# A change to a kernel

A Trainium2 kernel in raw Bass. Each change is traced through the code before it is run; then its result is given, and at the end why.

## The inputs

The reference program's inputs, by name, type and shape:

~~~text
L0_attn_x: float32 [8, 1024, 256]
L0_attn_w_qkv: float32 [768, 256]
L0_attn_w_proj: float32 [256, 256]
L0_attn_b_proj: float32 [256]
L0_ffn_gate_w: float32 [16, 256]
L0_ffn_gate_b: float32 [16]
L0_ffn_We1: float32 [16, 256, 128]
L0_ffn_be1: float32 [16, 128]
L0_ffn_We2: float32 [16, 128, 256]
L0_ffn_be2: float32 [16, 256]
L0_ffn_We3: float32 [16, 256, 128]
L0_ffn_be3: float32 [16, 128]
L0_ffn_ws1: float32 [256, 256]
L0_ffn_bs1: float32 [256]
L0_ffn_ws2: float32 [256, 256]
L0_ffn_bs2: float32 [256]
L0_ffn_ws3: float32 [256, 256]
L0_ffn_bs3: float32 [256]
~~~

## The kernel

This version passes the check below. Parts that the changes do not touch are left out, as marked.

~~~python
from contextlib import ExitStack
import numpy as np
import concourse.bass as bass
from concourse import mybir
FP32, BF16 = mybir.dt.float32, mybir.dt.bfloat16
I32, U32 = mybir.dt.int32, mybir.dt.uint32
ALU, ACT, AX = mybir.AluOpType, mybir.ActivationFunctionType, mybir.AxisListType
P = 128
BATCHES, SEQ, C = 8, 1024, 256
TOKENS = BATCHES * SEQ
NT = SEQ // P
KC = C // P
E, GROUPS, INTER = 16, 4, 128
PER_GROUP = E // GROUPS
SHARED = 2 * INTER
HALF = SEQ // 2
HEADS, HD = 16, 16
# ... lines 18 to 24 stand in the diff
SPARE_TILES = TILES - 2 * TOKENS // P
XG_ROWS = SPARE + SPARE_TILES * P
TQ = P * 2
BE13, BE2 = 0, E * 2 * INTER
BS2 = BE2 + E * C
BPROJ = BS2 + C
NBIAS = BPROJ + C
LOOPED = (6, 142)
class Names:
    pass
class At:
    def __init__(self, k, q=0, n=4):
        self.k, self.q, self.n = k, q, n
    def __add__(self, d):
        return At(self.k + d, self.q, self.n)
    def times(self, m, d=0):
        if isinstance(self.q, int):
            return m * (self.n * self.q + self.k) + d
        return self.q * (m * self.n) + (m * self.k + d)
    def slot(self, n):
        return self.k % n
    def turn(self, n, m, d=0):
        if isinstance(self.q, int):
            return m * ((self.n * self.q + self.k) // n) + d
        return self.q * (m * (self.n // n)) + (m * (self.k // n) + d)
def wait(eng, sem, count):
    if not isinstance(count, int) or count > 0:
        eng.wait_ge(sem, count)
def apart(eng, passed):
    eng.sem_inc(passed, 1)
class Chain:
    def __init__(self, eng, sem, base=0, passed=None):
        self.eng, self.sem, self.base, self.n, self.passed = eng, sem, base, 0, passed
    def did(self, ins):
        self.n += 1
        ins.then_inc(self.sem, 1)
    def settle(self):
        self.eng.wait_ge(self.sem, self.base + self.n)
        if self.passed is not None:
            apart(self.eng, self.passed)
    def then(self, ins):
        self.did(ins)
        self.settle()
def allocate(nc, ctx):
    m = Names()
    def sb(name, shape, dt=FP32):
        return ctx.enter_context(nc.sbuf_tensor(name, shape, dt))
    m.xres = sb("xres", [P, BATCHES, NT, C])
    m.w13 = sb("w13", [P, E * KC * 2 * INTER])
    m.w2 = sb("w2", [P, E * C])
    m.bias_rows = sb("bias_rows", [P, NBIAS], BF16)
# ... lines 76 to 85 left out
    m.ones3 = sb("ones3", [P, P], BF16)
    m.ones_b = sb("ones_b", [P, P], BF16)
    m.before = sb("before", [P, P], BF16)
    m.rev = sb("rev", [P, E])
    m.earlier = sb("earlier", [P, GROUPS, GROUPS])
    m.region0 = sb("region0", [P, E])
    m.part = sb("part", [P, 1])
    m.tile_no = sb("tile_no", [P, 2])
# ... lines 94 to 96 left out
    m.pad = sb("pad", [P, ROW])
# ... lines 98 to 101 left out
    m.mv = sb("mv", [P, NT, 2])
    m.ve = sb("ve", [P, NT])
    m.rstd = sb("rstd", [P, NT])
    m.mr = sb("mr", [P, NT])
    m.nmr = sb("nmr", [P, NT])
    m.mx = sb("mx", [P, NT])
# ... lines 108 to 116 stand in the diff
    m.pr = sb("pr", [P, NT, E])
    m.sc = sb("sc", [P, NT, E])
    m.ms = sb("ms", [P, NT, E])
    m.e1 = sb("e1", [P, NT, E])
    m.ms2 = sb("ms2", [P, NT, E])
    m.pos = sb("pos", [P, NT, E])
    m.chosen = sb("chosen", [P, 2, NT, E])
# ... lines 124 to 135 left out
    m.weight = sb("weight", [P, 2, NT])
# ... lines 137 to 139 left out
    m.carry = sb("carry", [P, E])
# ... lines 141 to 146 left out
    m.past = sb("past", [P, 2, E])
    m.past_d = sb("past_d", [P, 2, E])
# ... lines 149 to 158 stand in the diff
    m.k_sb = sb("k_sb", [P, 2, C])
    m.v_sb = sb("v_sb", [P, 2, KC, P + 1])
# ... lines 161 to 165 left out
    m.bank = [ctx.enter_context(nc.psum_tensor(f"bank{i}", [P, 512], FP32)) for i in range(8)]
    m.xs = [m.rows[:, h * NT * ROW:(h + 1) * NT * ROW].rearrange("p (i r) -> p i r", i=NT) for h in range(2)]
    m.yl = m.rows[:, 0:2 * NT * C].rearrange("p (k n) -> p k n", k=2)
    m.yl2 = m.w13[:, 0:2 * NT * C].rearrange("p (k n) -> p k n", k=2)
    def part(at, n, width):
        return m.rows[:, at:at + n * width].rearrange("p (n w) -> p n w", n=n)
    m.rin = part(0, 4, ROW)
# ... lines 173 to 177 left out
    m.table = m.xnT[0:1, 0, 0:2 * TQ].bitcast(I32)
    m.gT = m.work[:, 0:2 * HALF].rearrange("p (m n) -> p m n", m=2)
    m.silu = m.work[:, 2 * HALF:4 * HALF].rearrange("p (m n) -> p m n", m=2)
    m.qT = m.work[:, :].rearrange("p (m n) -> p m n", m=2)
    return m
def setup_stage(nc, m, d, sem):
    m.passed = sem("waits_passed")
    made, loaded, split, bounced, zeroed = (sem(n) for n in (
# ... lines 186 to 192 left out
    with nc.Block() as block:
        @block.sync
        def _(sp):
            sp.dma_start(bias_f, d.biases.rearrange("(p f) -> p f", p=P)).then_inc(loaded, 16)
# ... lines 197 to 205 left out
            sp.dma_start(m.bias_rows[0:3, :], d.bias_parts).then_inc(placed, 16)
            sp.wait_ge(placed, 16)
        @block.vector
        def _(dve):
            ch = Chain(dve, chain_s)
            nc.vector.memset(m.bias_rows[:, :].bitcast(U32), 0).then_inc(zeroed, 1)
            dve.wait_ge(loaded, 16)
# ... lines 213 to 224 left out
        def _(pool):
# ... lines 226 to 246 left out
            ch.did(nc.gpsimd.affine_select(out=m.earlier[:], in_=m.earlier[:], compare_op=ALU.is_ge, fill=1.0,
                                           base=0, pattern=[[-1, GROUPS], [1, GROUPS]], channel_multiplier=0))
            hm = m.head_mask[:].rearrange("p (h d) -> p h d", d=HD)
            ch.did(nc.gpsimd.affine_select(out=hm, in_=hm, compare_op=ALU.is_ge, fill=0.0, base=0,
                                           pattern=[[-HD, CH], [0, HD]], channel_multiplier=1))
# ... lines 252 to 258 stand in the diff
            ch.did(nc.gpsimd.affine_select(out=m.head_of[:], in_=m.head_of[:], compare_op=ALU.is_ge, fill=0.0,
# ... lines 260 to 266 stand in the diff
    s.rstd_ready = sem(f"rstd_ready{layer}")
    s.xn_ready = sem(f"xn_ready{layer}")
# ... lines 269 to 271 left out
    s.shift_ready = sem(f"shift_ready{layer}")
# ... lines 273 to 285 left out
    s.pads_ready = sem(f"pads_ready{layer}")
    s.rows_ready = sem(f"rows_ready{layer}")
# ... lines 288 to 293 stand in the diff
        x_in, weights_in = sem("x_in"), sem("ffn_weights_in")
        later_in, spare_out = sem("later_weights_in"), sem("spare_out")
        loads = [(m.gate_w[:], d.gate_w), (m.gate_b[:], d.gate_b), (m.ws1[:], d.ws1), (m.ws3[:], d.ws3),
                 (m.ws2[:], d.ws2), (m.bs1[:], d.bs1), (m.bs3[:], d.bs3)]
    xT_ps, logits_ps, rank_ps = m.bank[0:2], m.bank[2], m.bank[3]
    h1_ps, h3_ps = m.bank[4:6], m.bank[6:8]
    y_ps = [h1_ps[0], h3_ps[0]]
    logits = logits_ps[:, 0:NT * E].rearrange("p (i e) -> p i e", e=E)
    ranks = rank_ps[:, 0:(NT + 1) * E].rearrange("p (i e) -> p i e", e=E)
    def batches(eng, body):
        body(At(0, n=2))
        body(At(1, n=2))
        with eng.Fori(1, BATCHES // 2 - 1) as q:
            body(At(0, q, n=2))
            body(At(1, q, n=2))
        body(At(BATCHES - 2, n=2))
        body(At(BATCHES - 1, n=2))
# ... lines 311 to 320 stand in the diff
                sp.dma_start(dst, src).then_inc(weights_in, 16)
            sp.wait_ge(x_in, 16)
            with sp.Fori(1, BATCHES) as b:
                sp.dma_start(m.xres[:, bass.ds(b, 1), :, :].rearrange("p b j c -> p (b j c)"),
                             xv[bass.ds(b, 1)].rearrange("b p n -> (b p) n")).then_inc(x_in, 16)
                sp.wait_ge(x_in, b * 16 + 16)
                apart(sp, m.passed)
            for dst, src in ((m.w13[:], d.w13), (m.w2[:], d.w2), (m.w_qkv[:], d.w_qkv), (m.w_proj[:], d.w_proj)):
                sp.dma_start(dst, src).then_inc(later_in, 16)
            for i in range(SPARE_TILES):
                sp.dma_start(d.xg[SPARE + i * P:SPARE + (i + 1) * P, :], m.pad[:]).then_inc(spare_out, 16)
# ... lines 332 to 337 stand in the diff
                wait(pe, s.xn_ready, b.times(1, 1))
                for n in range(4):
                    g, c = divmod(n, KC)
                    wait(pe, s.xT_copied, b.times(4, n - 1))
                    for j in range(4):
                        last = nc.tensor.transpose(xT_ps[n % 2][:, j * P:(j + 1) * P],
                                                   m.xs[b.slot(2)][:, 4 * g + j, c * P:(c + 1) * P], m.ident[:])
                    last.then_inc(s.xT_ready, 1)
# ... lines 346 to 352 left out
            def up(b, u):
# ... lines 354 to 384 left out
            transpose(At(0, n=2))
            def body(b):
                gate(b)
# ... lines 388 to 395 stand in the diff
                down(b, 1)
            batches(pe, body)
            pe.wait_ge(s.table_ready, 1)
            for n in range(4):
                last = nc.tensor.matmul(xT_ps[0][:, n * P:(n + 1) * P], m.tabf[:, n:n + 1].to_broadcast([P, P]),
# ... lines 401 to 403 left out
        def _(act):
            def normalise(b):
                wait(act, s.rstd_ready, b.times(1, 1))
                for i in range(NT):
                    last = nc.scalar.activation(
                        m.xs[b.slot(2)][:, i, 0:C], m.xres[:, bass.ds(b.times(1), 1), i, :].rearrange("p b c -> p (b c)"),
                        ACT.Identity, bias=m.nmr[:, i:i + 1], scale=m.rstd[:, i:i + 1])
                last.then_inc(s.xn_ready, 1)
            def copy_xT(b):
                for n in range(4):
                    g, c = divmod(n, KC)
                    wait(act, s.xT_ready, b.times(4, n + 1))
                    nc.scalar.copy(m.xnT[:, c, g * HALF:(g + 1) * HALF], xT_ps[n % 2][:]).then_inc(s.xT_copied, 1)
            def silu(b, u):
                mi = u % 2
                wait(act, s.h1_ready, b.times(4, u + 1))
                nc.scalar.activation(m.silu[:, mi, :], h1_ps[mi][:], ACT.Silu,
                                     bias=m.bs1[:, mi:mi + 1]).then_inc(s.silu_ready, 1)
            def body(b):
                wait(act, s.shift_ready, b.times(1, 1))
# ... lines 424 to 432 stand in the diff
            if layer == 0:
                act.wait_ge(weights_in, 16 * len(loads))
            normalise(At(0, n=2))
            copy_xT(At(0, n=2))
            batches(act, body)
        @block.vector
        def _(dve):
            def stats(b):
                if layer == 0:
                    wait(dve, x_in, b.times(16, 16))
                apart(dve, m.passed)
                for i in range(NT):
                    last = nc.vector.bn_stats(
                        m.stat[:, i, :], m.xres[:, bass.ds(b.times(1), 1), i, :].rearrange("p b c -> p (b c)"))
                return last
            def aggregate():
                for i in range(NT):
                    last = nc.vector.bn_aggr(m.mv[:, i, :], m.stat[:, i, :])
                last.then_inc(s.stats_ready, 1)
            def gated(b, u):
                mi = u % 2
                wait(dve, s.h3_ready, b.times(4, u + 1))
                wait(dve, s.silu_ready, b.times(4, u + 1))
                nc.vector.scalar_tensor_tensor(m.gT[:, mi, :], h3_ps[mi][:], m.bs3[:, mi:mi + 1], m.silu[:, mi, :],
                                               ALU.add, ALU.mult).then_inc(s.gated_ready, 1)
            def add_shared(b, k):
                wait(dve, s.y_ready, b.times(4, k + 1))
# ... lines 460 to 478 stand in the diff
                ch.then(TT(m.lo[:], pairs[:, :, :, 0], pairs[:, :, :, 1], ALU.min))
                ch.did(TT(m.t1[:], m.hi[:, :, 0:1], m.hi[:, :, 1:2], ALU.max))
                ch.did(TT(m.mn[:], m.hi[:, :, 0:1], m.hi[:, :, 1:2], ALU.min))
                ch.then(TT(m.ml[:], m.lo[:, :, 0:1], m.lo[:, :, 1:2], ALU.max))
                ch.then(TT(m.t2[:], m.mn[:], m.ml[:], ALU.max))
                ch.then(TT(m.gs[:], m.t1[:], m.t2[:], ALU.add))
            def group_mask(b, ch):
# ... lines 486 to 490 left out
                ch.then(TT(m.eq[:], m.eq[:], earlier, ALU.mult))
                ch.then(TT(m.gt[:], m.gt[:], m.eq[:], ALU.add))
                ch.then(TR(m.rk[:], m.gt[:], AX.X, ALU.add))
                ch.then(nc.vector.tensor_scalar(m.cap[:], m.rk[:].rearrange("p i g -> p (i g)"), 1.5, -2e38,
                                                ALU.subtract, ALU.mult))
                ch.then(TT(m.ms[:].rearrange("p i (g u) -> p (i g) u", u=PER_GROUP),
# ... lines 497 to 513 stand in the diff
                for k in range(2):
                    last = TT(m.prod[:, k], m.chosen[:, k], m.pr[:], ALU.mult)
                ch.then(last)
                TR(m.weight[:].rearrange("p k i -> p (k i)"), flat, AX.X, ALU.add).then_inc(s.weights_ready, 1)
            def slots(b, ch):
# ... lines 519 to 521 left out
                TT(m.carry[:], m.carry[:], ranks[:, NT, :], ALU.add).then_inc(s.rank_read, 1)
# ... lines 523 to 525 left out
                ch.then(TR(m.slot_f[:].rearrange("p k i -> p (k i)"), m.prod[:].rearrange("p k i e -> p (k i) e"),
                           AX.X, ALU.add))
                nc.vector.tensor_copy(m.slots[:, b.slot(2)], m.slot_f[:]).then_inc(s.slots_ready, 1)
                wait(dve, s.rank_read, b.times(1, 1))
            def body(b):
                ch = Chain(dve, s.route_steps, b.times(ROUTE_STEPS, 1))
# ... lines 532 to 552 stand in the diff
                add_shared(b, 2)
                add_shared(b, 3)
                assert ch.n == ROUTE_STEPS, ch.n
            ch = Chain(dve, s.route_steps)
            if layer == 0:
                dve.wait_ge(weights_in, 16 * len(loads))
            nc.vector.tensor_copy(m.carry[:], m.region0[:])
            ch.then(stats(At(0, n=2)))
            aggregate()
# ... lines 562 to 568 stand in the diff
            ch.then(nc.vector.tensor_copy(m.nt[:], m.cs[:]))
            ch.did(nc.vector.tensor_scalar(m.delta[:], m.nt[:], float(-P), float(REGION), ALU.mult, ALU.add))
            a, b_, step = m.nt, m.inc_a, 1
            while step < E:
                ch.did(nc.vector.tensor_copy(b_[:, 0:step], a[:, 0:step]))
                ch.then(TT(b_[:, step:], a[:, step:], a[:, 0:E - step], ALU.add))
                a, b_, step = b_, (m.inc_b if b_ is m.inc_a else m.inc_a), 2 * step
            inc = a[:].rearrange("p (o e) -> p o e", o=1).to_broadcast([P, 2, E])
            no = m.tile_no[:].rearrange("p (j o) -> p j o", o=1).to_broadcast([P, 2, E])
            ch.then(TT(m.past[:], no, inc, ALU.is_ge))
# ... lines 579 to 591 stand in the diff
                wait(pool, s.stats_ready, b.times(1, 1))
                wait(pool, scattered[b.slot(2)], b.turn(2, 16 * 2 * NT))
                apart(pool, m.passed)
                ch.then(nc.gpsimd.tensor_scalar(m.ve[:], m.mv[:, :, 1], LN_EPS, None, ALU.add))
                ch.then(nc.gpsimd.tensor_tensor(m.rstd[:], m.ve[:], m.minus_half[:], ALU.pow))
                ch.then(nc.gpsimd.tensor_tensor(m.mr[:], m.mv[:, :, 0], m.rstd[:], ALU.mult))
# ... lines 598 to 615 stand in the diff
                    for i in range(NT):
                        nc.gpsimd.indirect_dma_start(
                            out=d.xg, out_offset=bass.IndirectOffsetOnAxis(ap=m.slots[:, b.slot(2), k, i:i + 1], axis=0),
                            in_=xs[:, i, :], in_offset=None).then_inc(scattered[b.slot(2)], 16)
            small = dict(allow_small_or_imprecise_dtypes=True)
# ... lines 621 to 634 stand in the diff
    s.rT_copied = sem(f"rT_copied{layer}")
    s.rh_ready = sem(f"rh_ready{layer}")
# ... lines 637 to 641 left out
    s.ry_scaled = sem(f"ry_scaled{layer}")
    s.rmeta_ready = sem(f"rmeta_ready{layer}")
    s.rmeta_steps = sem(f"rmeta_steps{layer}")
# ... lines 645 to 655 stand in the diff
            step(At(t))
    def real(t):
        return not isinstance(t.q, int) or 0 <= t.k < TILES
    with nc.Block() as block:
        @block.sync
        def _(sp):
            def load(t):
                wait(sp, s.rT_ready, t.times(1, -3))
                wait(sp, s.rmeta_ready, t.times(1, -3))
                apart(sp, m.passed)
                row = sp.value_load(m.table[0:1, bass.ds(t.times(1, TQ), 1)], min_val=0, max_val=XG_ROWS - P)
                sp.dma_start(m.rin[:, t.slot(4), :], d.xg[bass.ds(row, P), :]).then_inc(rows_in[t.slot(4)], 16)
# ... lines 668 to 673 stand in the diff
                    wait(pe, rows_in[a.slot(4)], a.turn(4, 16, 16))
                    wait(pe, s.rT_copied, a.times(1, -1))
                    for c in range(KC):
                        last = nc.tensor.transpose(rT_ps[a.slot(2)][:, c * P:(c + 1) * P],
# ... lines 678 to 692 stand in the diff
                    wait(pe, s.rgated_ready, g.times(1, 1))
                    wait(pe, s.rgT_copied, g.times(1, -1))
                    nc.tensor.transpose(gT_ps[g.slot(2)][:, 0:P], m.rg[:, g.slot(2), :],
# ... lines 696 to 710 stand in the diff
                a = t + 1
                if real(a):
                    wait(act, s.rT_ready, a.times(1, 1))
                    wait(act, s.rh_ready, a.times(1, -1))
                    nc.scalar.copy(m.rT[:, a.slot(2), :], rT_ps[a.slot(2)][:, 0:C]).then_inc(s.rT_copied, 1)
# ... lines 716 to 721 left out
                if real(g):
                    wait(act, s.rgT_ready, g.times(1, 1))
                    wait(act, s.ry_ready, g.times(1, -1))
                    nc.scalar.copy(m.rgT[:, g.slot(2), :], gT_ps[g.slot(2)][:, 0:P]).then_inc(s.rgT_copied, 1)
            steps(act, step)
# ... lines 727 to 738 stand in the diff
                    wait(dve, rows_out[y.slot(4)], y.turn(4, 16))
# ... lines 740 to 763 stand in the diff
                apart(pool, m.passed)
                nc.gpsimd.indirect_dma_start(
# ... lines 766 to 777 stand in the diff
    s = Names()
    s.routed_in = sem("routed_in")
    s.combined = sem("combined")
    s.a_stats_ready = sem("a_stats_ready")
    s.a_rstd_ready = sem("a_rstd_ready")
    s.a_xn_ready = sem("a_xn_ready")
# ... lines 784 to 798 left out
    s.a_rstd_steps = sem("a_rstd_steps")
    s.v_ones = sem("v_ones")
    xT_ps, kv_ps, ctx_ps, q_ps = (m.bank[2 * n:2 * n + 2] for n in range(4))
# ... lines 802 to 805 left out
        body(At(0, n=1))
# ... lines 807 to 809 left out
    def is_last(b):
        return isinstance(b.q, int) and b.k == BATCHES - 1
    with nc.Block() as block:
        @block.sync
        def _(sp):
            yv = d.yt.rearrange("(k b p j) c -> b p k (j c)", k=2, b=BATCHES, p=P)
            def load(b):
                wait(sp, s.combined, b.times(1))
                sp.dma_start(m.yl, yv[bass.ds(b.times(1), 1)].rearrange("b p k n -> (b p) k n")
                             ).then_inc(s.routed_in, 16)
            batches(sp, load)
        @block.tensor
        def _(pe):
            def transpose(b):
                wait(pe, s.a_xn_ready, b.times(1, 1))
                for n in range(4):
                    g, c = divmod(n, KC)
                    wait(pe, s.a_xT_copied, b.times(4, n - 1))
                    for j in range(4):
                        last = nc.tensor.transpose(xT_ps[n % 2][:, j * P:(j + 1) * P],
                                                   xn[:, 4 * g + j, c * P:(c + 1) * P], m.ident[:])
                    last.then_inc(s.a_xT_ready, 1)
# ... lines 832 to 894 left out
                        project(b, i - 2)
            transpose(At(0, n=1))
# ... lines 897 to 915 stand in the diff
                    nc.scalar.activation(m.k_sb[:, i % 2, :], kv_ps[i % 2][:, 0:C], ACT.Relu)
# ... lines 917 to 936 stand in the diff
        def _(dve):
            STEPS = 2 + 2 * NT
            TT = nc.vector.tensor_tensor
            def combine(b, ch):
                x = m.xres[:, bass.ds(b.times(1), 1), :, :].rearrange("p b i c -> p (b i c)")
                wait(dve, s.routed_in, b.times(16, 16))
                ch.then(TT(x, x, m.yl[:, 0, :], ALU.add))
                TT(x, x, m.yl[:, 1, :], ALU.add).then_inc(s.combined, 1)
                wait(dve, s.combined, b.times(1, 1))
                apart(dve, m.passed)
                for i in range(NT):
                    last = nc.vector.bn_stats(
                        m.stat[:, i, :], m.xres[:, bass.ds(b.times(1), 1), i, :].rearrange("p b c -> p (b c)"))
                ch.did(last)
                ch.settle()
                apart(dve, m.passed)
                for i in range(NT):
                    last = nc.vector.bn_aggr(m.mv[:, i, :], m.stat[:, i, :])
                last.then_inc(s.a_stats_ready, 1)
            def mixer(b):
                wait(dve, s.ctx_ready, b.times(NT, NT))
                for c in range(KC):
                    TT(m.mix[:, c, 0:P], ctx_ps[c][:, 0:P], m.head_mask[:], ALU.mult)
                    last = nc.vector.tensor_scalar(m.mix[:, c, P:W], m.head_of[:], ctx_ps[c][:, P:P + 1], None,
                                                   ALU.mult)
                last.then_inc(s.mixer_ready, 1)
            def scale(b, i, ch):
# ... lines 964 to 968 left out
                TT(m.o_sb[:, i % 2, :].rearrange("p (c h d) -> p c h d", c=KC, h=CH),
                   o[:, :, 0:P].rearrange("p c (h d) -> p c h d", h=CH),
                   m.z[:, i % 2].rearrange("p c (h o) -> p c h o", o=1).to_broadcast([P, KC, CH, HD]),
                   ALU.mult).then_inc(s.out_scaled, 1)
            def add(b, i):
                wait(dve, s.proj_ready, b.times(NT, i + 1))
                x = m.xres[:, bass.ds(b.times(1), 1), i, :].rearrange("p b c -> p (b c)")
                TT(x, x, proj_ps[i % 2][:, 0:C], ALU.add).then_inc(s.proj_added, 1)
# ... lines 977 to 986 stand in the diff
                    if i >= 2:
                        add(b, i - 2)
            batches(dve, body)
        @block.gpsimd
        def _(pool):
            def rstd(b):
                ch = Chain(pool, s.a_rstd_steps, b.times(3), m.passed)
                wait(pool, s.a_stats_ready, b.times(1, 1))
                apart(pool, m.passed)
                ch.then(nc.gpsimd.tensor_scalar(m.ve[:], m.mv[:, :, 1], LN_EPS, None, ALU.add))
                ch.then(nc.gpsimd.tensor_tensor(m.rstd[:], m.ve[:], m.minus_half[:], ALU.pow))
                ch.then(nc.gpsimd.tensor_tensor(m.mr[:], m.mv[:, :, 0], m.rstd[:], ALU.mult))
                nc.gpsimd.tensor_scalar(m.nmr[:], m.mr[:], -1.0, None, ALU.mult).then_inc(s.a_rstd_ready, 1)
            batches(pool, rstd)
def final_stage(nc, m, d, sem):
# ... lines 1002 to 1005 left out
        body(At(0, n=2))
        body(At(1, n=2))
# ... lines 1008 to 1010 left out
    with nc.Block() as block:
        @block.sync
        def _(sp):
            yv = d.yt.rearrange("(k b p j) c -> b p k (j c)", k=2, b=BATCHES, p=P)
            def load(b):
                wait(sp, added, b.times(1, -1))
                sp.dma_start(buf[b.slot(2)], yv[bass.ds(b.times(1), 1)].rearrange("b p k n -> (b p) k n")
                             ).then_inc(routed_in[b.slot(2)], 16)
            batches(sp, load)
        @block.vector
        def _(dve):
            def body(b):
                x = m.xres[:, bass.ds(b.times(1), 1), :, :].rearrange("p b i c -> p (b i c)")
                y = buf[b.slot(2)]
                wait(dve, routed_in[b.slot(2)], b.turn(2, 16, 16))
                Chain(dve, steps_s, b.times(1)).then(nc.vector.tensor_tensor(x, x, y[:, 0, :], ALU.add))
                nc.vector.tensor_tensor(x, x, y[:, 1, :], ALU.add).then_inc(added, 1)
            batches(dve, body)
        @block.scalar
        def _(act):
            ov = d.out.rearrange("b (p j) c -> b p (j c)", p=P)
            def store(b):
                wait(act, added, b.times(1, 1))
                act.dma_start(ov[bass.ds(b.times(1), 1)].rearrange("b p n -> (b p) n"),
                              m.xres[:, bass.ds(b.times(1), 1), :, :].rearrange("p b i c -> p (b i c)")
                              ).then_inc(stored, 16)
            batches(act, store)
            act.wait_ge(stored, 16 * BATCHES)
def build(nc, drams):
# ... lines 1040 to 1043 left out
    d.w13 = drams["w13"]
    d.w2 = drams["w2"]
# ... lines 1046 to 1054 left out
    d.xg = nc.dram_tensor("expert_rows", (XG_ROWS, ROW), FP32, kind="Internal").ap()
# ... lines 1056 to 1059 left out
        def sem(name):
            return ctx.enter_context(nc.semaphore(name))
# ... lines 1062 to 1068 left out
def kernel(**inputs):
# ... lines 1070 to 1073 left out
    def chunks(w):
        return w.reshape(-1, P, w.shape[1]).transpose(1, 0, 2)
    w13 = np.concatenate([a[f + "We1"], a[f + "We3"]], axis=2)
    be13 = np.concatenate([a[f + "be1"], a[f + "be3"]], axis=1)
    laid = {
# ... lines 1079 to 1085 stand in the diff
        "ws2": chunks(a[f + "ws2"]),
        "bs1": a[f + "bs1"].reshape(KC, P).T,
        "bs3": a[f + "bs3"].reshape(KC, P).T,
# ... lines 1089 to 1103 left out
~~~

## The check

Each version is built for the chip and then run in the instruction-level simulator with its race detector on. The run must end, and the outputs must be finite and agree with the reference within bounds. A version can fail by a data race, a semaphore race, a deadlock, NaN or inf, wrong values, a read of memory that it has not written, or a refusal by the build. The simulator fills memory that was never written with NaN and refuses most reads of bytes that still belong to an earlier tile.

## Change 1, to the kernel above

~~~diff
--- before.py
+++ after.py
@@ -18,7 +18,7 @@
 CH = P // HD
 LN_EPS = 1e-5
 EPS = float(np.finfo(np.float32).eps)
-ROW = C + 4
+ROW = C + 5
 REGION = TOKENS + P
 TILES = 2 * TOKENS // P + E
 SPARE = E * REGION
@@ -108,9 +108,8 @@
     m.sm = sb("sm", [P, NT])
     m.rs = sb("rs", [P, NT])
     m.m1 = sb("m1", [P, NT])
-    m.r1 = sb("r1", [P, NT])
+    m.rr = sb("rr", [P, 2, NT])
     m.m2 = sb("m2", [P, NT])
-    m.r2 = sb("r2", [P, NT])
     m.tok = sb("tok", [P, NT])
     m.sh = sb("sh", [P, NT, E])
     m.ex = sb("ex", [P, NT, E])
@@ -149,10 +148,10 @@
     m.tabf = sb("tabf", [P, 4])
     m.tabr = sb("tabr", [P, 2])
     m.first = sb("first", [P, 2])
-    m.pad_to = sb("pad_to", [P, E], U32)
+    m.pad_to = sb("pad_to", [P, E], I32)
     m.expert_of = sb("expert_of", [P, TILES])
     m.rf = sb("rf", [P, 4, 2])
-    m.rw2 = sb("rw2", [P, 4, 2])
+    m.rw0 = sb("rw0", [P, 4])
     m.rw = sb("rw", [P, 4])
     m.rdest = sb("rdest", [P, 4], U32)
     m.xn = sb("xn", [P, NT, C])
@@ -252,7 +251,7 @@
             ch.did(nc.gpsimd.affine_select(out=m.head_of[:], in_=m.head_of[:], compare_op=ALU.is_ge, fill=0.0,
                                            base=0, pattern=[[-HD, CH]], channel_multiplier=1))
             ch.did(nc.gpsimd.memset(m.pad[:, C:C + 1], float(2 * TOKENS)))
-            ch.did(nc.gpsimd.memset(m.pad[:, C + 1:C + 2], -1.0))
+            ch.did(nc.gpsimd.memset(m.pad[:, C + 1:C + 3], -1.0))
             ch.settle()
             ch.did(nc.gpsimd.affine_select(out=hm, in_=hm, compare_op=ALU.is_ge, fill=0.0, base=HD - 1,
                                            pattern=[[HD, CH], [0, HD]], channel_multiplier=-1))
@@ -260,7 +259,7 @@
                                            base=HD - 1, pattern=[[HD, CH]], channel_multiplier=-1))
             ch.settle()
 ROUTE_STEPS = 35
-META_STEPS = 7
+META_STEPS = 6
 def ffn_route_stage(nc, m, d, sem, layer):
     s = Names()
     s.stats_ready = sem(f"stats_ready{layer}")
@@ -288,6 +287,7 @@
     s.table_ready = sem(f"table_ready{layer}")
     s.route_steps = sem(f"route_steps{layer}")
     s.meta_steps = sem(f"meta_steps{layer}")
+    s.meta_written = sem(f"meta_written{layer}")
     scattered = [sem(f"scattered{layer}_{h}") for h in range(2)]
     padded = sem(f"padded{layer}")
     if layer == 0:
@@ -311,10 +311,7 @@
     def is_last(b):
         return isinstance(b.q, int) and b.k == BATCHES - 1
     with nc.Block() as block:
-        @block.sync
-        def _(sp):
-            if layer:
-                return
+        def load_all(sp):
             xv = d.x.rearrange("b (p j) c -> b p (j c)", p=P)
             sp.dma_start(m.xres[:, 0, :, :].rearrange("p j c -> p (j c)"), xv[0]).then_inc(x_in, 16)
             for dst, src in loads:
@@ -332,6 +329,17 @@
             sp.wait_ge(weights_in, 16 * len(loads))
             sp.wait_ge(later_in, 64)
             sp.wait_ge(spare_out, 16 * SPARE_TILES)
+        @block.sync
+        def _(sp):
+            if layer == 0:
+                load_all(sp)
+            sp.wait_ge(s.pads_ready, 1)
+            _, starts = nc.values_load_multi_w_load_instructions(
+                m.pad_to[0:1, :], engines=(sp.engine,), min_val=0, max_val=SPARE - P,
+                skip_runtime_bounds_check_because="a region holds a row for every token and a tile more")
+            for start in starts:
+                sp.dma_start(d.xg[bass.ds(start, P), :], m.pad[:]).then_inc(padded, 16)
+            sp.wait_ge(padded, 16 * E)
         @block.tensor
         def _(pe):
             def transpose(b):
@@ -388,8 +396,8 @@
                 up(b, 0)
                 up(b, 1)
                 down(b, 0)
+                up(b, 2)
                 rank(b)
-                up(b, 2)
                 up(b, 3)
                 if not is_last(b):
                     transpose(b + 1)
@@ -424,9 +432,9 @@
                 nc.scalar.activation(m.ex[:], m.sh[:], ACT.Exp).then_inc(s.exp_ready, 1)
                 silu(b, 0)
                 silu(b, 1)
+                silu(b, 2)
                 if not is_last(b):
                     normalise(b + 1)
-                silu(b, 2)
                 silu(b, 3)
                 if not is_last(b):
                     copy_xT(b + 1)
@@ -460,19 +468,19 @@
                 x = m.xres[:, bass.ds(b.times(1), 1), 2 * k:2 * k + 2, :].rearrange("p b t c -> p (b t c)")
                 nc.vector.scalar_tensor_tensor(x, y_ps[k % 2][:], 0.5, x, ALU.mult, ALU.add).then_inc(s.y_added, 1)
             def per_tile(ap):
-                return ap[:].rearrange("p (i o) -> p i o", o=1).to_broadcast([P, NT, E])
+                return ap.rearrange("p (i o) -> p i o", o=1).to_broadcast([P, NT, E])
             def per_expert(ap):
                 return ap[:].rearrange("p (o e) -> p o e", o=1).to_broadcast([P, NT, E])
             TT, TR = nc.vector.tensor_tensor, nc.vector.tensor_reduce
             def scores(b, ch):
                 wait(dve, s.logits_ready, b.times(1, 1))
                 ch.then(TR(m.mx[:], logits, AX.X, ALU.max))
-                TT(m.sh[:], logits, per_tile(m.mx), ALU.subtract).then_inc(s.shift_ready, 1)
+                TT(m.sh[:], logits, per_tile(m.mx[:]), ALU.subtract).then_inc(s.shift_ready, 1)
             def groups(b, ch):
                 wait(dve, s.exp_ready, b.times(1, 1))
                 ch.then(TR(m.sm[:], m.ex[:], AX.X, ALU.add))
                 ch.then(nc.vector.reciprocal(m.rs[:], m.sm[:]))
-                ch.then(TT(m.pr[:], m.ex[:], per_tile(m.rs), ALU.mult))
+                ch.then(TT(m.pr[:], m.ex[:], per_tile(m.rs[:]), ALU.mult))
                 ch.then(TT(m.sc[:], m.pr[:], per_expert(m.gate_b), ALU.add))
                 pairs = m.sc[:].rearrange("p i (g u v) -> p (i g) u v", u=2, v=2)
                 ch.did(TT(m.hi[:], pairs[:, :, :, 0], pairs[:, :, :, 1], ALU.max))
@@ -497,17 +505,17 @@
                            m.sc[:].rearrange("p i (g u) -> p (i g) u", u=PER_GROUP),
                            m.cap[:].rearrange("p (n o) -> p n o", o=1).to_broadcast([P, NT * GROUPS, PER_GROUP]),
                            ALU.min))
-            def choose(ch, scores_ap, best, k, r):
+            def choose(ch, scores_ap, best, k):
                 ch.then(TR(best[:], scores_ap, AX.X, ALU.max))
-                ch.then(TT(m.e1[:], scores_ap, per_tile(best), ALU.is_equal))
+                ch.then(TT(m.e1[:], scores_ap, per_tile(best[:]), ALU.is_equal))
                 ch.then(TT(m.e1[:], m.e1[:], per_expert(m.rev), ALU.mult))
-                ch.then(TR(r[:], m.e1[:], AX.X, ALU.max))
-                ch.then(TT(m.chosen[:, k], per_expert(m.rev), per_tile(r), ALU.is_equal))
+                ch.then(TR(m.rr[:, k], m.e1[:], AX.X, ALU.max))
+                ch.then(TT(m.chosen[:, k], per_expert(m.rev), per_tile(m.rr[:, k]), ALU.is_equal))
             def second(b, ch):
                 ch.then(nc.vector.scalar_tensor_tensor(
                     m.ms2[:].rearrange("p i e -> p (i e)"), m.chosen[:, 0].rearrange("p i e -> p (i e)"), -3e38,
                     m.ms[:].rearrange("p i e -> p (i e)"), ALU.mult, ALU.add))
-                choose(ch, m.ms2[:], m.m2, 1, m.r2)
+                choose(ch, m.ms2[:], m.m2, 1)
                 TT(m.sel[:, 0:NT, :], m.chosen[:, 0], m.chosen[:, 1], ALU.add).then_inc(s.sel_ready, 1)
             def weights(b, ch):
                 flat = m.prod[:].rearrange("p k i e -> p (k i) e")
@@ -532,21 +540,20 @@
                 scores(b, ch)
                 groups(b, ch)
                 gated(b, 0)
+                if is_last(b):
+                    ch.then(nc.vector.tensor_copy(m.first[:], m.tile_no[:]))
+                else:
+                    ch.then(stats(b + 1))
+                    apart(dve, m.passed)
+                    aggregate()
+                gated(b, 1)
                 group_mask(b, ch)
-                choose(ch, m.ms[:], m.m1, 0, m.r1)
-                gated(b, 1)
+                add_shared(b, 0)
+                wait(dve, s.meta_written, b.times(1))
+                choose(ch, m.ms[:], m.m1, 0)
+                add_shared(b, 1)
                 second(b, ch)
                 weights(b, ch)
-                add_shared(b, 0)
-                add_shared(b, 1)
-                if not is_last(b):
-                    last = stats(b + 1)
-                else:
-                    last = nc.vector.tensor_copy(m.first[:], m.tile_no[:])
-                ch.then(last)
-                if not is_last(b):
-                    apart(dve, m.passed)
-                    aggregate()
                 gated(b, 2)
                 slots(b, ch)
                 gated(b, 3)
@@ -562,7 +569,7 @@
             batches(dve, body)
             ch = Chain(dve, s.route_steps, BATCHES * ROUTE_STEPS + 1)
             dve.wait_ge(s.rank_read, BATCHES)
-            ch.did(nc.vector.tensor_scalar(m.pad_to[:], m.carry[:], m.part[:], None, ALU.add))
+            nc.vector.tensor_copy(m.pad_to[:], m.carry[:]).then_inc(s.pads_ready, 1)
             ch.then(TT(m.nt[:], m.carry[:], m.region0[:], ALU.subtract))
             ch.then(nc.vector.tensor_scalar(m.ci[:], m.nt[:], float(P - 1), None, ALU.add))
             ch.then(nc.vector.tensor_scalar(m.cs[:], m.ci[:], 7, None, ALU.arith_shift_right))
@@ -579,13 +586,13 @@
             ch.did(TR(m.tabr[:], m.past[:], AX.X, ALU.add))
             ch.then(TT(m.past_d[:], m.past[:], m.delta[:].rearrange("p (o e) -> p o e", o=1).to_broadcast([P, 2, E]),
                        ALU.mult))
-            ch.did(nc.vector.tensor_scalar(m.tabf[:, 0:2], m.tabr[:], float(E - 1), None, ALU.min))
+            ch.did(nc.vector.tensor_scalar(m.tabf[:, 0:2], m.tabr[:], float(E - 1), float(C), ALU.min, ALU.mult))
             ch.then(TR(m.first[:], m.past_d[:], AX.X, ALU.add))
             nc.vector.scalar_tensor_tensor(m.tabf[:, 2:4], m.tile_no[:], float(P), m.first[:], ALU.mult,
                                            ALU.add).then_inc(s.table_ready, 1)
             dve.wait_ge(s.rows_ready, 1)
             nc.vector.tensor_copy(m.table, xT_ps[0][0:1, :])
-            nc.vector.tensor_copy(m.expert_of[:], xT_ps[0][:, 0:TILES])
+            nc.vector.tensor_scalar(m.expert_of[:], xT_ps[0][:, 0:TILES], 1.0 / C, None, ALU.mult)
         @block.gpsimd
         def _(pool):
             def rstd(b, ch):
@@ -598,18 +605,18 @@
                 nc.gpsimd.tensor_scalar(m.nmr[:], m.mr[:], -1.0, None, ALU.mult).then_inc(s.rstd_ready, 1)
             def body(b):
                 ch = Chain(pool, s.meta_steps, b.times(META_STEPS, 3), m.passed)
+                if not is_last(b):
+                    rstd(b + 1, ch)
                 xs = m.xs[b.slot(2)]
                 wait(pool, s.xn_ready, b.times(1, 1))
                 wait(pool, s.weights_ready, b.times(1, 1))
                 apart(pool, m.passed)
                 ch.did(nc.gpsimd.tensor_copy(xs[:, :, C:C + 1], m.tok[:].rearrange("p (i o) -> p i o", o=1)))
-                ch.did(nc.gpsimd.tensor_scalar(xs[:, :, C + 1:C + 2], m.r1[:].rearrange("p (i o) -> p i o", o=1),
+                ch.did(nc.gpsimd.tensor_scalar(xs[:, :, C + 1:C + 3], m.rr[:].rearrange("p k i -> p i k"),
                                                -1.0, float(E), ALU.mult, ALU.add))
-                ch.then(nc.gpsimd.tensor_scalar(xs[:, :, C + 2:C + 4], m.weight[:].rearrange("p k i -> p i k"),
+                ch.then(nc.gpsimd.tensor_scalar(xs[:, :, C + 3:C + 5], m.weight[:].rearrange("p k i -> p i k"),
                                                 0.5, None, ALU.mult))
-                ch.then(nc.gpsimd.tensor_scalar(m.tok[:], m.tok[:], float(SEQ), None, ALU.add))
-                if not is_last(b):
-                    rstd(b + 1, ch)
+                nc.gpsimd.tensor_scalar(m.tok[:], m.tok[:], float(SEQ), None, ALU.add).then_inc(s.meta_written, 1)
                 wait(pool, s.slots_ready, b.times(1, 1))
                 apart(pool, m.passed)
                 for k in range(2):
@@ -621,14 +628,8 @@
             nc.gpsimd.iota(m.tok[:], [[1, NT]], base=0, channel_multiplier=NT, **small)
             rstd(At(0, n=2), Chain(pool, s.meta_steps, 0, m.passed))
             batches(pool, body)
-            pool.wait_ge(s.route_steps, BATCHES * ROUTE_STEPS + 2)
-            for e in range(E):
-                nc.gpsimd.indirect_dma_start(
-                    out=d.xg, out_offset=bass.IndirectOffsetOnAxis(ap=m.pad_to[:, e:e + 1], axis=0),
-                    in_=m.pad[:], in_offset=None).then_inc(padded, 16)
             for h in range(2):
                 pool.wait_ge(scattered[h], 16 * NT * BATCHES)
-            pool.wait_ge(padded, 16 * E)
 def routed_stage(nc, m, d, sem, layer):
     s = Names()
     s.rT_ready = sem(f"rT_ready{layer}")
@@ -645,11 +646,13 @@
     rows_in = [sem(f"rows_in{layer}_{n}") for n in range(4)]
     rows_out = [sem(f"rows_out{layer}_{n}") for n in range(4)]
     rT_ps, h_ps, gT_ps, y_ps = (m.bank[2 * n:2 * n + 2] for n in range(4))
-    def steps(eng, step):
+    def steps(eng, step, begin=None):
         lo, hi = LOOPED
         for t in range(-1, lo):
             step(At(t))
         with eng.Fori(0, (hi - lo) // 4) as q:
+            if begin:
+                begin(q)
             for r in range(4):
                 step(At(lo + r, q))
         for t in range(hi, TILES + 2):
@@ -668,6 +671,16 @@
             steps(sp, lambda t: load(t) if real(t) else None)
         @block.tensor
         def _(pe):
+            values = []
+            def begin(q):
+                _, loaded = nc.values_load_multi_w_load_instructions(
+                    m.table[0:1, bass.ds(q * 4 + (LOOPED[0] - 2), 6)], engines=(pe.engine,),
+                    min_val=0, max_val=(E - 1) * C, skip_runtime_bounds_check_because="the table's making bounds them")
+                values[:] = loaded
+            def weights_at(t):
+                if not isinstance(t.q, int):
+                    return values[t.k - (LOOPED[0] - 2)]
+                return pe.value_load(m.table[0:1, t.k:t.k + 1], min_val=0, max_val=(E - 1) * C)
             def step(t):
                 a = t + 1
                 if real(a):
@@ -678,15 +691,15 @@
                                                    m.rin[:, a.slot(4), c * P:(c + 1) * P], m.ident[:])
                     last.then_inc(s.rT_ready, 1)
                 if real(t):
-                    e = pe.value_load(m.table[0:1, bass.ds(t.times(1), 1)], min_val=0, max_val=E - 1)
+                    e = weights_at(t)
                     wait(pe, s.rT_copied, t.times(1, 1))
                     wait(pe, s.rgated_ready, t.times(1, -1))
                     h = h_ps[t.slot(2)][:, 0:2 * INTER]
                     for c in range(KC):
                         nc.tensor.matmul(h, m.rT[:, t.slot(2), c * P:(c + 1) * P],
-                                         m.w13[:, bass.ds(e * (KC * 2 * INTER) + c * 2 * INTER, 2 * INTER)],
+                                         m.w13[:, c * E * C:(c + 1) * E * C][:, bass.ds(e, C)],
                                          start=c == 0, stop=False)
-                    nc.tensor.matmul(h, m.ones3[:], m.bias_rows[:, bass.ds(e * (2 * INTER) + BE13, 2 * INTER)],
+                    nc.tensor.matmul(h, m.ones3[:], m.bias_rows[:, BE13:BE13 + E * C][:, bass.ds(e, C)],
                                      start=False, stop=True).then_inc(s.rh_ready, 1)
                 g = t + -1
                 if real(g):
@@ -696,15 +709,15 @@
                                         m.ident[:]).then_inc(s.rgT_ready, 1)
                 y = t + -2
                 if real(y):
-                    e = pe.value_load(m.table[0:1, bass.ds(y.times(1), 1)], min_val=0, max_val=E - 1)
+                    e = weights_at(y)
                     wait(pe, s.rgT_copied, y.times(1, 1))
                     wait(pe, s.ry_scaled, y.times(1, -1))
                     nc.tensor.matmul(y_ps[y.slot(2)][:, 0:C], m.rgT[:, y.slot(2), :],
-                                     m.w2[:, bass.ds(e * C, C)], start=True, stop=False)
+                                     m.w2[:, bass.ds(e, C)], start=True, stop=False)
                     nc.tensor.matmul(y_ps[y.slot(2)][:, 0:C], m.ones3[:],
-                                     m.bias_rows[:, bass.ds(e * C + BE2, C)],
+                                     m.bias_rows[:, BE2:BE2 + E * C][:, bass.ds(e, C)],
                                      start=False, stop=True).then_inc(s.ry_ready, 1)
-            steps(pe, step)
+            steps(pe, step, begin)
         @block.scalar
         def _(act):
             def step(t):
@@ -727,12 +740,26 @@
         @block.vector
         def _(dve):
             def step(t):
+                a, y = t + 1, t + -2
+                n = a.slot(4)
+                r, flag = m.rin[:, n, :], m.rf[:, n, :]
+                ch = Chain(dve, s.rmeta_steps, a.times(2))
+                if real(a):
+                    wait(dve, rows_in[n], a.turn(4, 16, 16))
+                    wait(dve, rows_out[n], a.turn(4, 16))
+                    ch.did(nc.vector.tensor_tensor(flag, r[:, C + 1:C + 3],
+                                                   m.expert_of[:, bass.ds(a.times(1), 1)].to_broadcast([P, 2]),
+                                                   ALU.is_equal))
                 if real(t):
                     wait(dve, s.rsilu_ready, t.times(1, 1))
                     wait(dve, s.rgT_ready, t.times(1, -1))
                     nc.vector.tensor_tensor(m.rg[:, t.slot(2), :], h_ps[t.slot(2)][:, INTER:2 * INTER],
                                             m.rsilu[:, t.slot(2), :], ALU.mult).then_inc(s.rgated_ready, 1)
-                y = t + -2
+                if real(a):
+                    ch.settle()
+                    nc.vector.tensor_scalar(m.rdest[:, n:n + 1], flag[:, 1:2], float(TOKENS), r[:, C:C + 1],
+                                            ALU.mult, ALU.add)
+                    ch.did(nc.vector.tensor_scalar(m.rw0[:, n:n + 1], flag[:, 0:1], r[:, C + 3:C + 4], None, ALU.mult))
                 if real(y):
                     wait(dve, s.ry_ready, y.times(1, 1))
                     wait(dve, s.rmeta_ready, y.times(1, 1))
@@ -740,24 +767,13 @@
                     nc.vector.tensor_scalar(m.ry[:, y.slot(4), :], y_ps[y.slot(2)][:, 0:C],
                                             m.rw[:, y.slot(4):y.slot(4) + 1], None,
                                             ALU.mult).then_inc(s.ry_scaled, 1)
+                if real(a):
+                    ch.settle()
+                    nc.vector.scalar_tensor_tensor(m.rw[:, n:n + 1], flag[:, 1:2], r[:, C + 4:C + 5],
+                                                   m.rw0[:, n:n + 1], ALU.mult, ALU.add).then_inc(s.rmeta_ready, 1)
             steps(dve, step)
         @block.gpsimd
         def _(pool):
-            def meta(t):
-                n = t.slot(4)
-                r = m.rin[:, n, :]
-                ch = Chain(pool, s.rmeta_steps, t.times(5), m.passed)
-                wait(pool, rows_in[n], t.turn(4, 16, 16))
-                wait(pool, s.ry_scaled, t.times(1, -3))
-                wait(pool, rows_out[n], t.turn(4, 16))
-                ch.then(nc.gpsimd.tensor_tensor(m.rf[:, n, 1:2], r[:, C + 1:C + 2],
-                                                m.expert_of[:, bass.ds(t.times(1), 1)], ALU.subtract))
-                ch.then(nc.gpsimd.tensor_scalar(m.rf[:, n, 0:1], m.rf[:, n, 1:2], 0.0, None, ALU.is_equal))
-                ch.then(nc.gpsimd.tensor_scalar(m.rf[:, n, 1:2], m.rf[:, n, 0:1], -1.0, 1.0, ALU.mult, ALU.add))
-                ch.then(nc.gpsimd.tensor_tensor(m.rw2[:, n, :], m.rf[:, n, :], r[:, C + 2:C + 4], ALU.mult))
-                ch.did(nc.gpsimd.tensor_tensor(m.rw[:, n:n + 1], m.rw2[:, n, 0:1], m.rw2[:, n, 1:2], ALU.add))
-                nc.gpsimd.tensor_scalar(m.rdest[:, n:n + 1], m.rf[:, n, 1:2], float(TOKENS), r[:, C:C + 1],
-                                        ALU.mult, ALU.add).then_inc(s.rmeta_ready, 1)
             def scatter(y):
                 wait(pool, s.ry_scaled, y.times(1, 1))
                 wait(pool, s.rmeta_ready, y.times(1, 1))
@@ -766,12 +782,7 @@
                     out=d.yt, out_offset=bass.IndirectOffsetOnAxis(ap=m.rdest[:, y.slot(4):y.slot(4) + 1], axis=0),
                     in_=m.ry[:, y.slot(4), :], in_offset=None,
                     bounds_check=2 * TOKENS - 1, oob_is_err=False).then_inc(rows_out[y.slot(4)], 16)
-            def step(t):
-                if real(t):
-                    meta(t)
-                if real(t + -2):
-                    scatter(t + -2)
-            steps(pool, step)
+            steps(pool, lambda t: scatter(t + -2) if real(t + -2) else None)
             for n in range(4):
                 pool.wait_ge(rows_out[n], 16 * (TILES // 4))
 def attention_stage(nc, m, d, sem):
@@ -897,19 +908,22 @@
             batches(pe, body)
         @block.scalar
         def _(act):
-            def normalise(b):
+            def normalise(b, tiles):
                 wait(act, s.a_rstd_ready, b.times(1, 1))
-                for i in range(NT):
+                for i in tiles:
                     last = nc.scalar.activation(
                         xn[:, i, :], m.xres[:, bass.ds(b.times(1), 1), i, :].rearrange("p b c -> p (b c)"),
                         ACT.Identity, bias=m.nmr[:, i:i + 1], scale=m.rstd[:, i:i + 1])
-                last.then_inc(s.a_xn_ready, 1)
+                if i == NT - 1:
+                    last.then_inc(s.a_xn_ready, 1)
             def copy_xT(b):
                 for n in range(4):
                     g, c = divmod(n, KC)
                     wait(act, s.a_xT_ready, b.times(4, n + 1))
                     nc.scalar.copy(m.xnT[:, c, g * HALF:(g + 1) * HALF], xT_ps[n % 2][:]).then_inc(s.a_xT_copied, 1)
             def body(b):
+                if not is_last(b):
+                    at = dict(zip(range(NT // 2 + 1, NT), (range(0, 3), range(3, 6), range(6, NT))))
                 for i in range(NT):
                     wait(act, s.kv_ready, b.times(NT, i + 1))
                     wait(act, s.ctx_ready, b.times(NT, i - 1))
@@ -917,20 +931,21 @@
                     nc.scalar.copy(m.v_sb[:, i % 2, :, 0:P],
                                    kv_ps[i % 2][:, C:2 * C].rearrange("p (c n) -> p c n", c=KC)
                                    ).then_inc(s.kv_copied, 1)
+                    if not is_last(b) and i in at:
+                        normalise(b + 1, at[i])
                 for n in range(4):
                     g, mi = divmod(n, 2)
                     wait(act, s.q_ready, b.times(4, n + 1))
                     nc.scalar.activation(m.qT[:, mi, g * HALF:(g + 1) * HALF], q_ps[n % 2][:],
                                          ACT.Relu).then_inc(s.q_copied, 1)
                 if not is_last(b):
-                    normalise(b + 1)
                     copy_xT(b + 1)
                 for i in range(NT):
                     wait(act, s.oT_ready, b.times(NT, i + 1))
                     wait(act, s.proj_ready, b.times(NT, i - 1))
                     nc.scalar.copy(m.oT[:, i % 2, :], oT_ps[i % 2][:, 0:C]).then_inc(s.oT_copied, 1)
             act.wait_ge(s.v_ones, 1)
-            normalise(At(0, n=1))
+            normalise(At(0, n=1), range(NT))
             copy_xT(At(0, n=1))
             batches(act, body)
         @block.vector
@@ -977,10 +992,10 @@
             nc.vector.memset(m.v_sb[:], 1.0).then_inc(s.v_ones, 1)
             combine(At(0, n=1), Chain(dve, s.a_steps))
             def body(b):
-                mixer(b)
                 ch = Chain(dve, s.a_steps, b.times(STEPS, 2))
                 if not is_last(b):
                     combine(b + 1, ch)
+                mixer(b)
                 for i in range(NT + 2):
                     if i < NT:
                         scale(b, i, ch)
@@ -1079,7 +1094,7 @@
         "x": a["L0_attn_x"],
         "gate_w": chunks(a[f + "gate_w"].T),
         "gate_b": np.broadcast_to(a[f + "gate_b"], (P, E)),
-        "w13": w13.reshape(E, KC, P, 2 * INTER).transpose(2, 0, 1, 3).reshape(P, -1),
+        "w13": w13.reshape(E, KC, P, 2 * INTER).transpose(2, 1, 0, 3).reshape(P, -1),
         "w2": a[f + "We2"].transpose(1, 0, 2).reshape(P, -1),
         "ws1": chunks(a[f + "ws1"]),
         "ws3": chunks(a[f + "ws3"]),
~~~

### Trace

1. Inventory.
   - `ROW` becomes 261. `r1`, `r2` become `rr`; `rw2` becomes `rw0`; `pad_to` becomes I32. The pad's -1 spans two columns, and `META_STEPS` is 6.
   - New semaphore `meta_written`. SP now writes the pad rows of `d.xg` from values loaded out of `pad_to`.
   - PE puts `rank` after `up(b, 2)`; ACT puts `silu(b, 2)` before `normalise(b + 1)`.
   - DVE moves `stats(b + 1)` and `add_shared` earlier. The table holds expert*C, and `expert_of` is scaled by 1/C.
   - Pool runs `rstd(b + 1)` first. `w13` is laid out chunk, expert.
   - Routed stage: PE loads six table entries per loop trip. The row metadata moves from Pool to DVE (`rf`, `rw0`, `rw`, `rdest`).
   - Attention: ACT normalises batch b+1 in three pieces inside the kv loop, and DVE runs `combine(b + 1, ch)` before `mixer(b)`.

2. Counts. Pool's body has three chain steps in `rstd` and three metadata steps, 6 in all, with base 6b+3; the preamble supplies the 3. DVE's routing steps are only permuted, so 35 stands. Routed DVE has two per tile, base 2a; its settles wait for 2a+1 and 2a+2. These agree.

3. Is `tok` safe without its chain wait? Pool's write in body(b-1) increments `meta_written`. DVE waits for it at b before `choose`, then gives `weights_ready`, which Pool awaits before reading `tok` in body(b). The same wait protects `rr` and `weight`, whose Pool reads are settled by the `ch.then` before the `tok` instruction. For b=0 the threshold is 0 and there is no earlier reader.

4. May `rstd(b + 1)` overwrite `rstd` and `nmr` before Pool's `xn_ready` wait? It first waits for `stats_ready` b+2. DVE gives that after `gated(b, 0)`, which needs `silu(b, 0)`, an ACT instruction issued after `normalise(b)`, and PE's work on the transposed xn. Batch b's readers are therefore finished. `mv` in the FFN stage is covered by the same path, since aggregate(b+1) also follows `gated(b, 0)`.

5. Does the FFN order deadlock? `up(b, 2)` shares banks 4 and 6 with `y_ps`. Its waits are in lines left out, but formerly `sel_ready` came before both `add_shared` calls, so `rank` never supplied that protection. DVE reaches `add_shared(b, 1)` without needing `rank`, then gives `sel_ready`; PE goes `up(b, 2)`, `rank`, `up(b, 3)`, and DVE goes `gated(b, 2)`, `slots`, `gated(b, 3)`. No cycle is seen.

6. Pads. The largest start is 15*8320 + 8192 = 132992 = `SPARE - P`. SP waits for `pads_ready` and later for 16*16 on `padded`. The pad rows follow the last scattered row of each region, so the bytes are disjoint. Pad rows carry -1 twice: both flags are 0, the destination is 16384, and the bound 16383 drops it. The pad's weight columns are set in lines left out.

7. Table and weights. C = 2*INTER = 256, so a value 256e indexes `w13`'s chunk, `w2` and both bias slices; 3840+256 = 4096 fits. A loop trip loads tiles 4+4q to 9+4q; t uses indices 2 to 5 and y uses 0 to 3. At q=33 the last is 141. Multiplying by 1/256 is exact.

8. Routed DVE. At t=-1, a=0: flags, settle at 1, `rdest` and `rw0`, settle at 2, `rw` with `rmeta_ready`. At a=4, `rows_out[0]` must reach 16; scatter(0) follows `ry_scaled` from step t=2, and this is step t=3, so it can arrive. It also orders the old reads of `rdest` and `rw`. SP reloads a `rin` slot only after `rmeta_ready` covers tile t-4. This holds in the loop too, where a's k runs 7 to 10.

9. Attention, ACT. At i=5 ACT needs `a_rstd_ready` b+2. If DVE still ran `mixer(b)` first, which waits for `ctx_ready` 8(b+1), ACT and DVE would block each other; the move of `combine` avoids that. `xn` is free, because `copy_xT(b)` waited for all four transposes' `a_xT_ready`.

10. What did `mixer(b)` in front of `combine(b + 1, ch)` use to order? It waited for `ctx_ready`, hence kv, transposes, `a_xn_ready` and `a_rstd_ready` of batch b. Trace the start by hand:
    - DVE runs `combine(At(0))`. Its last `bn_aggr(m.mv...)` raises `a_stats_ready` to 1.
    - Pool passes its wait for 1 and reads `m.mv[:, :, 1]` into `ve`, then `m.mv[:, :, 0]` in the `mr` step.
    - DVE enters body(0), makes the Chain and calls `combine(1)` at once. It waits for `routed_in` 32, its own chain, `combined` 2 and its own chain again, then writes `m.mv[:, i, :]`.

11. Does any of those waits pass through Pool? `routed_in` 32 comes from SP's load(1), which waits for `combined` 1, a DVE increment made before the batch 0 statistics. `a_steps` and `combined` are DVE's own. `apart` only increments `passed`. There is no path from Pool's reads to DVE's write. The Trainium skill's architecture overview states that engines run in parallel and synchronize only through semaphores, so DVE's rewrite of `mv` and Pool's two reads for batch 0 are unordered.

12. Is it so for later batches? At the start of body(b), b≥1, DVE has passed add(b-1, 7), which needed `proj_ready` 8b. Those projections need ACT's `oT` copies, issued after `normalise(b, ...)` and `copy_xT(b)`, which needed Pool's rstd(b). Order exists there, so the gap is batch 0 to batch 1 only. The attention stage runs it unconditionally.

13. Weighing. Routing, table and routed metadata close. SBUF growth is small and the total cannot be formed. The remaining finding is the missing order on `m.mv` between DVE's `bn_aggr` for batch 1 and Pool's reads for batch 0. Real timing probably lets Pool finish first, since DVE has a load and two large adds ahead, so values would likely be right; a detector that goes by ordering should still report it. The forecast is a data race.

Verdict before the run: it fails with a data race (chance of passing: 12 in 100).

### Result

The version failed with a data race.

~~~text
RaceCondition: Single-core race (core 0)
WRITE(mv) without proper synchronization with prior op READ(mv) which is Pool instruction #365, but this WRITE is only synchronized with Pool instructions through #364.
Prior Instruction I-5561 :  PL TensorScalarPtr out=[dt.float32@ve_set:[[8, 128], [1, 8]]] in=[dt.float32@mv_set+1:[[16, 128], [2, 8]], 0.00001] op0=AluOpType.add reverse0=False op1=AluOpType.bypass reverse1=False apply_transpose=False is_tensor_scalar_addr=False is_scalar_tensor_tensor=False is_tensor_tensor_scan=False negate_second_output=False  update:S[a_rstd_steps]++1
Current Instruction I-5127 : DVE BNStatsAggregate out=[dt.float32@mv_set:[[16, 128], [1, 2]]] in=[dt.float32@stat_set:[[48, 128], [1, 6]]] 
~~~

## Trying a fix

Step 11 found it: the WRITE is batch 1's `bn_aggr`, the READ Pool's `ve` step, #365. Likewise `rstd(1)` could overwrite `rstd` and `nmr` under ACT's `normalise` of batch 0. One DVE wait on `a_xn_ready` before `bn_aggr` orders both; `a_rstd_ready` would order only `mv`.

~~~diff
--- before.py
+++ after.py
@@ -965,4 +965,5 @@
                 ch.did(last)
                 ch.settle()
+                wait(dve, s.a_xn_ready, b.times(1))
                 apart(dve, m.passed)
                 for i in range(NT):
~~~

`a_xn_ready` at b follows ACT's normalisation of batch b-1, which follows Pool's last read of `mv`; the next `a_stats_ready` then also follows ACT's reads of `nmr` and `rstd`. Batch 0 skips the wait. Batch 1 needs only the preamble's `normalise`, and later batches have passed `add(b - 1, 7)`, so no cycle arises. `STEPS` stays 18. The main risk is another fault in a later stage that this one hid. Chance of passing: 87 in 100.

The patched version passed the check.

The run confirms that the added wait removes the report and that none follows in the simulator; the patched version was not run on a chip. The patch cures the fault and keeps `combine(b + 1, ch)` before `mixer(b)`. It gives up one overlap: batch 1's `bn_aggr` beside ACT's `normalise` of batch 0. Waits on `a_rstd_ready` in DVE and on `a_xn_ready` in Pool's `rstd` would be another place. No run tested the `rstd` and `nmr` hazard alone. One index in the text before the run is off: `combine(b)` is called in body(b-1), so for b of 2 or more DVE has by then passed `add(b - 2, 7)`, not `add(b - 1, 7)`. ACT's copies for that projection come after `normalise(b - 1, ...)`, so the new wait is already met there and no cycle arises.

## Why change 1 failed

In the kernel before the change `mixer(b)` came first. Its `ctx_ready` wait implied the kv products, the transposes, `a_xn_ready` and `a_rstd_ready` of batch b, so it protected `mv` from DVE and `rstd` and `nmr` from Pool.

The deciding rule is the one in the Trainium skill's architecture overview: engines run in parallel, ordered only by semaphores, and unsynced access to the same memory is a real hazard. A chip could therefore be harmed; whether its timing would expose it was not run.

The trace in hindsight. The forecast was right. Steps 10 to 12 decided it, and they hold: the message shows such a pair. One omission: step 13 has `m.mv` as the only remaining finding, but losing the `ctx_ready` wait ahead of `combine` also left ACT's batch 0 reads of `rstd` and `nmr` unordered with Pool's batch 1 writes. The patched version closes that with the same wait on `a_xn_ready`.

Steps 5 and 6 rested partly on left-out lines, which they say. Step 13's "values would likely be right" is a guess that no run tested. The failing run left the doubts closed in steps 2 to 9 open past the point of failure. The patched version leaves the FFN and routed stages as the change made them and passed, which supports those steps, step 4's claim about `mv` included, in the simulator only.

To carry over. When a call that rewrites a single buffer is moved ahead of a call that waits, list what that wait implied for every other engine still reading the buffer, and trace the first batch by hand. Then do the same for the buffers one step downstream, here `rstd` and `nmr` after `mv`.
